# Same-engine ordering of the Vector engine's work in the GAT edge pass (`gat_edges`)

A Trainium2 kernel in raw Bass, reviewed for correctness before it was run.

## The reference

~~~python
import numpy as np
import jax
import jax.numpy as jnp
def _softmax(x, axis=-1):
    return jax.nn.softmax(x, axis=axis)
def _gelu(x):
    return jax.nn.gelu(x, approximate=True)
def _silu(x):
    return jax.nn.silu(x)
def _sigmoid(x):
    return jax.nn.sigmoid(x)
def _layernorm(x, axis=-1, eps=1e-05):
    m = jnp.mean(x, axis=axis, keepdims=True)
    v = jnp.var(x, axis=axis, keepdims=True)
    return (x - m) / jnp.sqrt(v + eps)
def _scatter_add(tgt, idx, src, axis=0):
    return tgt.at[idx].add(src)
def _segment_sum(src, seg, n):
    return jax.ops.segment_sum(src, seg, n)
kernel_name = 'mk_gnn_preln_d2_gnn_r8_1206c7'
def setup_inputs(seed: int=0):
    np.random.seed(seed)
    _w = jnp.asarray
    def _rec_inputs():
        import jax
        import jax.numpy as jnp
        _gk = jax.random.key(seed)
        x = -0.0003713 + 1 * jax.random.normal(jax.random.fold_in(_gk, 1), (12500, 256), jnp.float32)
        src = jax.random.randint(jax.random.fold_in(_gk, 2), (200000,), 0, 12500, jnp.int32)
        dst = jax.random.randint(jax.random.fold_in(_gk, 3), (200000,), 0, 12500, jnp.int32)
        _o = jnp.argsort(dst, stable=True)
        src = src[_o]
        dst = dst[_o]
        edge_attr_16 = -0.000153872 + 1.00011 * jax.random.normal(jax.random.fold_in(_gk, 12), (200000, 16), jnp.float32)
        edge_attr_4 = 0.0007022 + 0.999661 * jax.random.normal(jax.random.fold_in(_gk, 13), (200000, 4), jnp.float32)
        return (x, src, dst, edge_attr_16, edge_attr_4)
    x, src, dst, edge_attr_16, edge_attr_4 = _rec_inputs()
    def _L0_gnn_setup():
        import jax, jax.numpy as jnp
        import numpy as np
        N, E, C, R, HID = (6250, 62500, 64, 16, 64)
        key = jax.random.key(seed)
        ks = jax.random.split(key, 24)
        g = lambda k, shape, s=1.0: jax.random.normal(k, shape, dtype=jnp.float32) * s
        cs = C ** (-0.5)
        inp = {'h': g(ks[0], (N, 4 * C)), 'edge_index': jax.random.randint(ks[1], (2, E), 0, N), 'edge_sh': g(ks[2], (E, 4)), 'edge_rbf': g(ks[3], (E, R)), 'W_up0': g(ks[4], (C, C), cs), 'W_up1': g(ks[5], (C, C), cs), 'M1': g(ks[6], (R, HID), R ** (-0.5)), 'M2': g(ks[7], (HID, HID), HID ** (-0.5)), 'M3': g(ks[8], (HID, HID), HID ** (-0.5)), 'M4': g(ks[9], (HID, 4 * C), HID ** (-0.5)), 'W_lin0': g(ks[10], (C, C), cs), 'W_lin1': g(ks[11], (C, C), cs), 'Wsc0': g(ks[12], (C, C), cs), 'Wsc1': g(ks[13], (C, C), cs), 'Wc0': g(ks[14], (C, 5)), 'Wc1': g(ks[15], (C, 4)), 'WB0': g(ks[16], (C, C), cs), 'WB1': g(ks[17], (C, C), cs), 'gamma0': jnp.ones((C,), jnp.float32), 'beta0': jnp.zeros((C,), jnp.float32), 'gamma1': jnp.ones((C,), jnp.float32)}
        return inp
    _L0_gnn_all = _L0_gnn_setup()
    _L0_gnn_in = {k: v for k, v in _L0_gnn_all.items() if k in ('W_up0', 'W_up1', 'M1', 'M2', 'M3', 'M4', 'W_lin0', 'W_lin1', 'Wsc0', 'Wsc1', 'Wc0', 'Wc1', 'WB0', 'WB1', 'gamma0', 'beta0', 'gamma1')}
    del _L0_gnn_all
    def _L1_gnn_setup():
        import jax, jax.numpy as jnp
        import numpy as np
        N_NODES = 6250
        N_EDGES = 100000
        IN_FEATS = 256
        OUT_FEATS = 64
        HEADS = 4
        NEG_SLOPE = 0.2
        W_SCALE = 0.05
        def gat_layer(h, src, dst, W, al, ar, b):
            H, F = al.shape
            n = h.shape[0]
            feat = (h @ W).reshape(n, H, F)
            el = jnp.sum(feat * al[None], axis=-1)
            er = jnp.sum(feat * ar[None], axis=-1)
            e = jax.nn.leaky_relu(el[src] + er[dst], NEG_SLOPE)
            m = jax.ops.segment_max(e, dst, num_segments=n)
            ex = jnp.exp(e - m[dst])
            denom = jax.ops.segment_sum(ex, dst, num_segments=n)
            a = ex / denom[dst]
            msg = feat[src] * a[:, :, None]
            out = jax.ops.segment_sum(msg, dst, num_segments=n)
            out = out + b.reshape(1, H, F)
            out = jax.nn.elu(out)
            return out.reshape(n, H * F)
        key = jax.random.key(seed)
        ks = jax.random.split(key, 12)
        h = jax.random.normal(ks[0], (N_NODES, IN_FEATS), dtype=jnp.float32)
        src = jax.random.randint(ks[1], (N_EDGES,), 0, N_NODES, dtype=jnp.int32)
        dst = jax.random.randint(ks[2], (N_EDGES,), 0, N_NODES, dtype=jnp.int32)
        W1 = jax.random.normal(ks[3], (IN_FEATS, HEADS * OUT_FEATS), dtype=jnp.float32) * W_SCALE
        al1 = jax.random.normal(ks[4], (HEADS, OUT_FEATS), dtype=jnp.float32) * W_SCALE
        ar1 = jax.random.normal(ks[5], (HEADS, OUT_FEATS), dtype=jnp.float32) * W_SCALE
        b1 = jnp.zeros((HEADS * OUT_FEATS,), dtype=jnp.float32)
        W2 = jax.random.normal(ks[6], (HEADS * OUT_FEATS, HEADS * OUT_FEATS), dtype=jnp.float32) * W_SCALE
        al2 = jax.random.normal(ks[7], (HEADS, OUT_FEATS), dtype=jnp.float32) * W_SCALE
        ar2 = jax.random.normal(ks[8], (HEADS, OUT_FEATS), dtype=jnp.float32) * W_SCALE
        b2 = jnp.zeros((HEADS * OUT_FEATS,), dtype=jnp.float32)
        return {'h': h, 'src': src, 'dst': dst, 'W1': W1, 'al1': al1, 'ar1': ar1, 'b1': b1, 'W2': W2, 'al2': al2, 'ar2': ar2, 'b2': b2}
    _L1_gnn_all = _L1_gnn_setup()
    _L1_gnn_in = {k: v for k, v in _L1_gnn_all.items() if k in ('W1', 'al1', 'ar1', 'b1', 'W2', 'al2', 'ar2', 'b2')}
    del _L1_gnn_all
    return {'x': x, 'src': src, 'dst': dst, 'edge_attr_16': edge_attr_16, 'edge_attr_4': edge_attr_4, 'L0_gnn_W_up0': _L0_gnn_in['W_up0'], 'L0_gnn_W_up1': _L0_gnn_in['W_up1'], 'L0_gnn_M1': _L0_gnn_in['M1'], 'L0_gnn_M2': _L0_gnn_in['M2'], 'L0_gnn_M3': _L0_gnn_in['M3'], 'L0_gnn_M4': _L0_gnn_in['M4'], 'L0_gnn_W_lin0': _L0_gnn_in['W_lin0'], 'L0_gnn_W_lin1': _L0_gnn_in['W_lin1'], 'L0_gnn_Wsc0': _L0_gnn_in['Wsc0'], 'L0_gnn_Wsc1': _L0_gnn_in['Wsc1'], 'L0_gnn_Wc0': _L0_gnn_in['Wc0'], 'L0_gnn_Wc1': _L0_gnn_in['Wc1'], 'L0_gnn_WB0': _L0_gnn_in['WB0'], 'L0_gnn_WB1': _L0_gnn_in['WB1'], 'L0_gnn_gamma0': _L0_gnn_in['gamma0'], 'L0_gnn_beta0': _L0_gnn_in['beta0'], 'L0_gnn_gamma1': _L0_gnn_in['gamma1'], 'L1_gnn_W1': _L1_gnn_in['W1'], 'L1_gnn_al1': _L1_gnn_in['al1'], 'L1_gnn_ar1': _L1_gnn_in['ar1'], 'L1_gnn_b1': _L1_gnn_in['b1'], 'L1_gnn_W2': _L1_gnn_in['W2'], 'L1_gnn_al2': _L1_gnn_in['al2'], 'L1_gnn_ar2': _L1_gnn_in['ar2'], 'L1_gnn_b2': _L1_gnn_in['b2']}
def reference(x, src, dst, edge_attr_16, edge_attr_4, L0_gnn_W_up0, L0_gnn_W_up1, L0_gnn_M1, L0_gnn_M2, L0_gnn_M3, L0_gnn_M4, L0_gnn_W_lin0, L0_gnn_W_lin1, L0_gnn_Wsc0, L0_gnn_Wsc1, L0_gnn_Wc0, L0_gnn_Wc1, L0_gnn_WB0, L0_gnn_WB1, L0_gnn_gamma0, L0_gnn_beta0, L0_gnn_gamma1, L1_gnn_W1, L1_gnn_al1, L1_gnn_ar1, L1_gnn_b1, L1_gnn_W2, L1_gnn_al2, L1_gnn_ar2, L1_gnn_b2):
    import jax
    import jax.numpy as jnp
    def _L0_gnn_ref(h, edge_index, edge_sh, edge_rbf, W_up0, W_up1, M1, M2, M3, M4, W_lin0, W_lin1, Wsc0, Wsc1, Wc0, Wc1, WB0, WB1, gamma0, beta0, gamma1):
        import jax, jax.numpy as jnp
        import numpy as np
        N, E, C, R, HID = (6250, 62500, 64, 16, 64)
        n = h.shape[0]
        h0 = h[:, :C]
        h1 = h[:, C:].reshape(n, C, 3)
        up0 = h0 @ W_up0
        up1 = jnp.einsum('ncx,cd->ndx', h1, W_up1)
        r = jax.nn.silu(edge_rbf @ M1)
        r = jax.nn.silu(r @ M2)
        r = jax.nn.silu(r @ M3)
        tpw = (r @ M4).reshape(-1, 4, C)
        snd, rcv = (edge_index[0], edge_index[1])
        x0 = up0[snd]
        x1 = up1[snd]
        sh0 = edge_sh[:, 0]
        sh1 = edge_sh[:, 1:]
        inv3 = 1.0 / jnp.sqrt(jnp.float32(3.0))
        m0e = tpw[:, 0] * x0 * sh0[:, None] + tpw[:, 3] * jnp.einsum('ecx,ex->ec', x1, sh1) * inv3
        m1e = tpw[:, 1][:, :, None] * x0[:, :, None] * sh1[:, None, :] + tpw[:, 2][:, :, None] * x1 * sh0[:, None, None]
        msg0 = jax.ops.segment_sum(m0e, rcv, num_segments=n)
        msg1 = jax.ops.segment_sum(m1e, rcv, num_segments=n)
        A0 = msg0 @ W_lin0
        A1 = jnp.einsum('ncx,cd->ndx', msg1, W_lin1)
        sc0 = h0 @ Wsc0
        sc1 = jnp.einsum('ncx,cd->ndx', h1, Wsc1)
        vv = jnp.sum(A1 * A1, -1)
        B0 = Wc0[:, 0] * A0 + Wc0[:, 1] * A0 * A0 + Wc0[:, 2] * vv + Wc0[:, 3] * A0 ** 3 + Wc0[:, 4] * A0 * vv
        B1 = (Wc1[:, 0] + Wc1[:, 1] * A0 + Wc1[:, 2] * A0 * A0 + Wc1[:, 3] * vv)[..., None] * A1
        o0 = B0 @ WB0 + sc0
        o1 = jnp.einsum('ncx,cd->ndx', B1, WB1) + sc1
        eps = jnp.float32(1e-05)
        mu = jnp.mean(o0, 0)
        xc = o0 - mu
        var = jnp.mean(xc * xc, 0)
        n0 = xc * jax.lax.rsqrt(var + eps) * gamma0 + beta0
        nrm1 = jnp.mean(jnp.sum(o1 * o1, -1) / 3.0, 0)
        n1 = o1 * (jax.lax.rsqrt(nrm1 + eps) * gamma1)[None, :, None]
        return jnp.concatenate([n0, n1.reshape(n, 3 * C)], -1)
    def _L1_gnn_ref(h, src, dst, W1, al1, ar1, b1, W2, al2, ar2, b2):
        import jax, jax.numpy as jnp
        import numpy as np
        N_NODES = 6250
        N_EDGES = 100000
        IN_FEATS = 256
        OUT_FEATS = 64
        HEADS = 4
        NEG_SLOPE = 0.2
        W_SCALE = 0.05
        def gat_layer(h, src, dst, W, al, ar, b):
            H, F = al.shape
            n = h.shape[0]
            feat = (h @ W).reshape(n, H, F)
            el = jnp.sum(feat * al[None], axis=-1)
            er = jnp.sum(feat * ar[None], axis=-1)
            e = jax.nn.leaky_relu(el[src] + er[dst], NEG_SLOPE)
            m = jax.ops.segment_max(e, dst, num_segments=n)
            ex = jnp.exp(e - m[dst])
            denom = jax.ops.segment_sum(ex, dst, num_segments=n)
            a = ex / denom[dst]
            msg = feat[src] * a[:, :, None]
            out = jax.ops.segment_sum(msg, dst, num_segments=n)
            out = out + b.reshape(1, H, F)
            out = jax.nn.elu(out)
            return out.reshape(n, H * F)
        h = gat_layer(h, src, dst, W1, al1, ar1, b1)
        h = gat_layer(h, src, dst, W2, al2, ar2, b2)
        return h
    edge_index = jnp.stack([src, dst])
    h = jnp.maximum(_layernorm(x, axis=-1), 0.0)
    x = x + _L0_gnn_ref(h, edge_index, edge_attr_4, edge_attr_16, L0_gnn_W_up0, L0_gnn_W_up1, L0_gnn_M1, L0_gnn_M2, L0_gnn_M3, L0_gnn_M4, L0_gnn_W_lin0, L0_gnn_W_lin1, L0_gnn_Wsc0, L0_gnn_Wsc1, L0_gnn_Wc0, L0_gnn_Wc1, L0_gnn_WB0, L0_gnn_WB1, L0_gnn_gamma0, L0_gnn_beta0, L0_gnn_gamma1)
    h = jnp.maximum(_layernorm(x, axis=-1), 0.0)
    x = x + _L1_gnn_ref(h, src, dst, L1_gnn_W1, L1_gnn_al1, L1_gnn_ar1, L1_gnn_b1, L1_gnn_W2, L1_gnn_al2, L1_gnn_ar2, L1_gnn_b2)
    return x
_drawn_inputs = setup_inputs
def setup_inputs(seed=0):
    import zlib
    import numpy as np
    out = dict(_drawn_inputs(seed))
    spreads = {'L0_gnn_gamma0': (1.0, 0.2),
     'L0_gnn_beta0': (0.0, 0.1),
     'L0_gnn_gamma1': (1.0, 0.2),
     'L1_gnn_b1': (0.0, 0.1),
     'L1_gnn_b2': (0.0, 0.1)}
    factors = {'L1_gnn_al1': 8.0, 'L1_gnn_ar1': 60.555, 'L1_gnn_al2': 64.0, 'L1_gnn_ar2': 196.394}
    for name, (base, spread) in spreads.items():
        noise = np.random.default_rng([zlib.crc32(name.encode()), seed]).standard_normal(out[name].shape)
        drawn = base * np.exp(spread * noise) if base else spread * noise
        out[name] = jnp.asarray(drawn.astype(out[name].dtype))
    for name, factor in factors.items():
        out[name] = (out[name] * factor).astype(out[name].dtype)
    return out
~~~

## The kernel before

This version passed the check below.

Parts that the change does not touch are left out, as marked.

~~~python
from contextlib import ExitStack
import numpy as np
import concourse.bass as bass
from concourse import mybir
F32, I32, BF16 = mybir.dt.float32, mybir.dt.int32, mybir.dt.bfloat16
ALU, ACT = mybir.AluOpType, mybir.ActivationFunctionType
X = mybir.AxisListType.X
P = 128
N, E, C, H, HID, R = 12500, 200000, 64, 4, 64, 16
D = 4 * C
NT = -(-N // P)
NP_ = NT * P
NPAIR = NT // 2
NQUAD = -(-NT // 4)
VALID = N - (NT - 1) * P
HALF = 4 * P
SBT = 32
SB = -(-E // (SBT * P))
T = SB * SBT
EP = T * P
TG = 14
TP = T // TG
CH = EP // P
CE = -(-E // P)
EC = P * CE
LAST = CE - (SB - 1) * SBT
ENDS = [(SB - 2, 0, 16), (SB - 2, 16, SBT)] + [(SB - 1, t, min(t + m, LAST)) for t, m in ((0, 15), (15, 17)) if t < LAST]
FILLED = min(8, CE - (T - 8))
GR = D + 2 * H
FR = D + H
SPARE = 4
BIG = 1.0e30
SKIP = float(1 << 22)
EPS = 1e-5
# ... lines 35 to 58 left out
def program(nc, a, out):
# ... lines 60 to 62 left out
    with top:
# ... lines 64 to 67 left out
        def sb(ctx, name, shape, dt=F32):
            return ctx.enter_context(nc.sbuf_tensor(unique(name), shape, dt))
        def pb(ctx, name, shape, dt=F32):
            return ctx.enter_context(nc.psum_tensor(unique(name), shape, dt))
        def sem(name):
            q.sems.append(nc.alloc_semaphore(name=unique(name)))
            return q.sems[-1]
        def dram(name, shape, dt=F32):
            return nc.dram_tensor(name, shape, dt, kind="Internal").ap()
# ... lines 77 to 130 left out
def head(nc, q):
    a, sb, pb = q.a, q.sb, q.pb
    line = a["dst_line"]
    B, XB, EB = 3, 5, 4
    LAG = 6
    with ExitStack() as c:
# ... lines 137 to 174 left out
        with nc.Block(no_gpsimd_drain=True) as block:
            @block.vector
            def _(eng):
                def flags():
# ... lines 179 to 192 left out
                    for j, v in enumerate((hi, lo)):
                        made["oh"] = dv.up(eng.tensor_tensor(oh[:, j, :, :], bc(v[:, :], 2, [TP, TG, P]),
                                                             bc(q.iota_f[:TP, :], 1, [TP, TG, P]), ALU.is_equal))
                    eng.wait_ge(dv.sem, made["pos"])
                    n = dv.up(eng.tensor_tensor(pos[:, :, :], pos[:, :, :], bc(q.iota_f[:TP, :], 1, [TP, TG, P]), ALU.mult))
                    eng.wait_ge(dv.sem, n)
                    made["lp"] = dv.up(eng.tensor_tensor_scan(flat(lp), flat(same), flat(pos), 0.0, ALU.mult, ALU.add))
                def counts():
# ... lines 201 to 206 left out
                    eng.wait_ge(dv.sem, f)
                    eng.wait_ge(dv.sem, made["lp"])
                    made["fi"] = dv.up(eng.tensor_tensor(fi[:, :].unsqueeze(2), fi[:, :].unsqueeze(2), lp[:, :, 0:1], ALU.add))
                    made["link"] = dv.up(eng.tensor_scalar(link[:, :], link[:, :], -SKIP, SKIP, ALU.mult, ALU.add))
                    made["whole"] = dv.up(eng.tensor_copy(same[:, :, :], bc(wh[:, :], 2, [TP, TG, P])))
                    eng.wait_ge(s_pre, 1)
                    k = dv.up(eng.tensor_scalar(cum[:, :], cum[:, :], pre[:, 0:1], None, ALU.add))
                    eng.wait_ge(dv.sem, made["link"])
                    eng.tensor_copy(q.head_idx[:, :], fi[:, :])
                    f = dv.up(eng.tensor_tensor(fi[:, :], fi[:, :], link[:, :], ALU.add))
# ... lines 217 to 240 left out
                def normed(i):
# ... lines 242 to 250 left out
                    ins.then_inc(s_z, 1)
                def before(i):
                    here = slice(2 * i, 2 * i + 2)
                    if i == 0:
# ... lines 255 to 259 left out
                    eng.wait_ge(dv.sem, n)
                    eng.tensor_reduce(q.upto[:, here], le[:, i % 2, :, :], X, ALU.add).then_inc(s_le, 1)
                eng.memset(q.eps_c[:, :], EPS).then_inc(s_wz, 1)
                eng.memset(wup[:, :, :], 0.0).then_inc(s_wz, 1)
# ... lines 264 to 272 left out
                for i in range(NPAIR):
# ... lines 274 to 282 left out
                    for j in range(compared(i - 1), compared(i)):
                        before(j)
                eng.wait_ge(dv.sem, made["lay"][-1])
            @block.gpsimd
            def _(eng):
                eng.iota(ii[:, :], pattern=[[1, P]], base=0, channel_multiplier=0).then_inc(s_io, 1)
                n = own.up(eng.memset(q.ident[:, :], 0.0))
                eng.wait_ge(own.sem, n)
                eng.affine_select(out=q.ident[:, :], in_=q.ident[:, :], compare_op=ALU.not_equal, fill=1.0, base=0,
                                  pattern=[[-1, P]], channel_multiplier=1).then_inc(s_id, 1)
                n = own.up(eng.memset(q.upper[:, :], 1.0))
                eng.wait_ge(own.sem, n)
                eng.affine_select(out=q.upper[:, :], in_=q.upper[:, :], compare_op=ALU.is_gt, fill=0.0, base=0,
                                  pattern=[[1, P]], channel_multiplier=-1).then_inc(s_up, 1)
# ... lines 297 to 300 left out
                eng.wait_ge(s_nid, 1)
                eng.wait_ge(dv.sem, made["cut_idx"])
                for i in range(NPAIR):
                    if i >= EB:
# ... lines 305 to 346 left out
            def _(eng):
                def histogram():
                    eng.wait_ge(dv.sem, made["oh"])
                    for g in range(TG):
                        ins = eng.matmul(hist[:, :], oh[:, 0, g, :], oh[:, 1, g, :], start=g == 0, stop=g == TG - 1)
                    ins.then_inc(s_hist, 1)
                def prefix():
                    eng.wait_ge(s_up, 1)
                    eng.wait_ge(dv.sem, made["cum"])
                    eng.matmul(pre[:, :], q.upper[:, :], cum[:, P - 1:P], start=True, stop=True).then_inc(s_pre, 1)
                    eng.wait_ge(dv.sem, made["cut"])
                    eng.transpose(hist[:, :], cum[:, :], q.ident[:, :]).then_inc(s_cumT, 1)
                def laid(n):
                    src, dst, g0 = lay[n]
                    eng.wait_ge(dv.sem, max(made["lp"] if src is lp else made["whole"], made["lay"][n - 2] if n > 1 else 0))
                    for g in range(g0, min(g0 + 4, TG)):
                        ins = eng.transpose(ps[n % 2][:, g % 4, 0:TP], src[:, g, :], q.ident[:TP, :TP])
# ... lines 364 to 414 left out
def layer0_edges(nc, q):
    a, sb, pb = q.a, q.sb, q.pb
    B = 4
    K = 2 * B
    BOTH = 3
    with ExitStack() as c:
# ... lines 421 to 461 left out
        radial = {1: 1, 2: 2, 4: 3, 5: 4, 6: 5, 8: 6}
        def over(eng, body):
            with eng.Fori(0, SB - 1) as i:
                body(i, False)
            body(SB - 1, True)
        with nc.Block() as block:
            @block.sync
            def _(eng):
# ... lines 470 to 473 left out
                def harmonics(i, g):
                    eng.dma_start(sh[:, g, :, :].rearrange("p t k -> p (t k)"), a["sh"][i * B + g, :, :]).then_inc(s_sh[g].sem, 16)
                def body(i, last):
                    for k in range(1, K + 1):
                        eng.wait_ge(s_ev.sem, s_ev.at(i, k - 1))
# ... lines 479 to 511 left out
            def _(eng):
                def body(i, last):
                    for k in range(1, K + 1):
                        eng.wait_ge(s_use.sem, s_use.at(i, k, back=1))
                        eng.nop(nofuse=True)
                        for j in range(filled(last, k)):
                            eng.indirect_dma_start(out=gb[:, group(k), half(k) + j, 0:4, :].rearrange("p a c -> p (a c)"), out_offset=None,
                                                   in_=q.table0[:, :],
                                                   in_offset=bass.IndirectOffsetOnAxis(ap=q.src[:, (i * K + k - 1) * 4 + j:(i * K + k - 1) * 4 + j + 1], axis=0)).then_inc(s_g[k - 1].sem, 16)
                for i in range(SB):
                    body(i, i == SB - 1)
            @block.tensor
            def _(eng):
# ... lines 525 to 539 left out
                def sums(i, k):
# ... lines 541 to 543 left out
                    for j in range(4):
                        parted = [msg[:, k % 4, j, :, :]] if j < BOTH else [msg[:, k % 4, j, :, :], tmp[:, k % 4, j, :, :]]
                        for y in parted:
                            ins = eng.matmul(po[:, j, :], sel[:, k % 4, j, :], y.rearrange("p a c -> p (a c)"), start=y is parted[0], stop=y is parted[-1])
                    ins.then_inc(s_sum.sem, 1)
                eng.wait_ge(s_m4, 1)
                eng.wait_ge(s_at[0].sem, 16)
# ... lines 551 to 557 left out
                first_layer(1)
                def body(i, last):
                    for k in range(1, K + 1):
                        if not (last and k == K):
# ... lines 562 to 580 left out
            def _(eng):
# ... lines 582 to 591 left out
                def choose(i, k):
                    eng.wait_ge(s_sq.sem, s_sq.at(i, k))
                    eng.wait_ge(s_sum.sem, s_sum.at(i, k - 4))
                    eng.activation(sel[:, k % 4, :, :], sq[:, 4 * (k % 2):4 * (k % 2) + 4, :], ACT.Relu, scale=-1.0, bias=1.0).then_inc(s_sel.sem, 1)
                def scaled(i, k):
# ... lines 597 to 601 left out
                def evac(i, k):
                    eng.wait_ge(s_sum.sem, s_sum.at(i, k))
                    eng.wait_ge(s_st[k % 4].sem, s_st[k % 4].at(i, k // 4))
                    eng.activation(ost[:, k % 4, :, :], po[:, :, :], ACT.Copy).then_inc(s_ev.sem, 1)
# ... lines 606 to 611 left out
                scaled(0, 1)
                def body(i, last):
                    for k in range(1, K + 1):
                        if not (last and k == K):
# ... lines 616 to 628 left out
            def _(eng):
# ... lines 630 to 646 left out
                def dot_products(i, k, last):
                    rows, factors = tiles(k)
                    n = filled(last, k)
                    if n > 0:
                        eng.wait_ge(s_g[k - 1].sem, s_g[k - 1].at(i, n))
                    if k % 2 == 1:
                        eng.wait_ge(s_sh[group(k)].sem, s_sh[group(k)].at(i))
# ... lines 654 to 656 left out
                def dot_second(k):
                    qd = tiles(k)[0][:, :, 4, :]
                    return eng.tensor_tensor(qd, qd, dots[:, k % 2, :, 2, :], ALU.add)
                def body(i, last):
                    for k in range(1, K + 1):
                        b, n = k % 4, 4 * (k - 1)
# ... lines 663 to 671 left out
                        total(i, k - 1)
                        eng.wait_ge(s_sum.sem, s_sum.at(i, k - 4))
                        eng.wait_ge(dv.sem, dv.at(i, n + 1))
                        eng.tensor_tensor(msg[:, b, :, 1:4, :], bc(w[:, :, 1, :], 2, [P, 4, 3, C]), s1, ALU.mult)
# ... lines 676 to 681 left out
                        eng.wait_ge(dv.sem, dv.at(i, n))
                        eng.tensor_tensor(both, rows[:, :, 0::4, :], w[:, :, 0::3, :], ALU.mult).then_inc(s_use.sem, 1)
                        if ahead:
                            eng.wait_ge(dv.sem, dv.at(i, n + 3))
# ... lines 686 to 693 left out
def stitch(nc, q):
    a, sb, pb = q.a, q.sb, q.pb
    CK, W = T // 4, SBT + 1
    with ExitStack() as c:
# ... lines 698 to 722 left out
        with nc.Block(no_gpsimd_drain=True) as block:
# ... lines 724 to 745 left out
            def _(eng):
# ... lines 747 to 749 left out
                def segments(n):
# ... lines 751 to 762 left out
                    elif n == 2:
                        eng.tensor_scalar(adds[:, :, 0, 1:], along, BIG, -BIG, ALU.mult, ALU.add).then_inc(s_copy, 1)
                    elif n == 3:
                        eng.tensor_scalar(backs[:, :, 0, 1:], along[:, :, ::-1], BIG, -BIG, ALU.mult, ALU.add).then_inc(s_copy, 1)
                    elif n == 4:
                        eng.tensor_copy(base[:, :], q.chunk_at[:, :])
                        eng.tensor_scalar(after[:, :], q.samep[:, 0:1], -SKIP, SKIP, ALU.mult, ALU.add)
                        eng.tensor_tensor_scan(lead[:, 1:], q.samep[:, 1:CE], q.samep[:, 1:CE], 1.0, ALU.mult, ALU.mult).then_inc(s_seg, 1)
                    elif n == 5:
                        eng.wait_ge(s_seg, 2)
                        eng.tensor_tensor(q.chunk_link[:, :], q.samep[:, 0:1].to_broadcast([P, H]), lead[:, CE - 1:CE].to_broadcast([P, H]), ALU.mult)
                        eng.tensor_reduce(first[:, :], lead[:, :], X, ALU.add).then_inc(s_seg, 1)
                    else:
                        eng.wait_ge(s_seg, 3)
# ... lines 777 to 819 left out
                def joined(x, gs):
# ... lines 821 to 823 left out
                    if x == 0:
                        eng.wait_ge(s_hd, 16 * TG)
                    eng.tensor_tensor(rows, rows, src.rearrange("p (g j) c -> p g (j c)", j=2), ALU.add).then_inc(s_fin, 1)
                counted()
                for n in range(7):
# ... lines 829 to 892 left out
def chunk_stitch(nc, q, name):
    sb, pb = q.sb, q.pb
    with ExitStack() as c:
# ... lines 896 to 911 left out
        AL, FH, FC = range(3)
        with nc.Block(no_gpsimd_drain=True) as block:
# ... lines 914 to 924 left out
            def _(eng):
# ... lines 926 to 931 left out
                eng.wait_ge(dv.sem, n)
                eng.tensor_tensor_scan(cm[:, 1:], add_w[:, :], pm[:H, 0:P], -BIG, ALU.add, ALU.max).then_inc(s_cm, 1)
                eng.wait_ge(s_cm, 1)
                n = dv.up(eng.tensor_tensor(gm[:, :], cm[:, 0:P], cm[:, 1:], ALU.subtract))
# ... lines 936 to 1002 left out
def layer0_update(nc, q):
    a, sb, pb = q.a, q.sb, q.pb
    RB = 3
    with ExitStack() as c:
# ... lines 1007 to 1030 left out
        with nc.Block() as block:
            @block.sync
            def _(eng):
# ... lines 1034 to 1041 left out
                for g in range(NQUAD):
# ... lines 1043 to 1047 left out
                    if g in (4, 14):
                        if g > 4:
                            eng.wait_ge(s_we, 2)
                        eng.dma_start(alr[:, :], a["L1_gnn_al1" if g == 4 else "L1_gnn_ar1"].rearrange("h c -> (h c)").partition_broadcast(P)).then_inc(s_gw, 16)
                for g in range(RB):
                    eng.wait_ge(s_pG, max(y for y in range(NQUAD) if y % RB == g) + 1)
                    eng.dma_start(q.x[g][:, :, :], nodes(a["x"], g)).then_inc(s_x, 16)
                eng.wait_ge(s_x, 48)
# ... lines 1056 to 1213 left out
def layer0_norm_and_gat_nodes(nc, q):
    a, sb, pb = q.a, q.sb, q.pb
    B = 3
    with ExitStack() as c:
# ... lines 1218 to 1235 left out
        with nc.Block(no_gpsimd_drain=True) as block:
            @block.sync
            def _(eng):
# ... lines 1239 to 1241 left out
                for g in range(NQUAD + 2):
# ... lines 1243 to 1249 left out
                    if g > 1:
                        y = g - 2
                        eng.wait_ge(s_f, y + 1)
                        eng.dma_start(nodes(q.table1, y), f[y % 2][:, 0:size(y), 0:FR]).then_inc(s_tab[y % 2], 16)
                        eng.dma_start(nodes(q.er_d, y), f[y % 2][:, 0:size(y), FR:GR]).then_inc(s_tab[y % 2], 16)
                for b in range(B):
                    eng.wait_ge(s_x1[b], 16 * times(NQUAD - 1 - b, B))
# ... lines 1257 to 1366 left out
def gat_output(nc, q, n):
    a, sb, pb = q.a, q.sb, q.pb
    B, F = 4, 3
    with ExitStack() as c:
        rows = [sb(c, f"rows{b}", [P, 4, GR]) for b in range(B)]
        v = [sb(c, f"v{b}", [P, 4, D]) for b in range(B)]
        XB = n
# ... lines 1374 to 1396 left out
        with nc.Block(no_gpsimd_drain=n == 1) as block:
            @block.sync
            def _(eng):
                if n == 1:
# ... lines 1401 to 1404 left out
                    for g in range(NQUAD):
                        eng.wait_ge(s_f, g + 1)
                        eng.dma_start(nodes(q.table1, g), f[g % F][:, 0:size(g), 0:FR]).then_inc(s_tab[g % F], 16)
                        eng.dma_start(nodes(q.er_d, g), f[g % F][:, 0:size(g), FR:GR]).then_inc(s_tab[g % F], 16)
                    for b in range(F):
                        eng.wait_ge(s_tab[b], 32 * ((NQUAD - b + F - 1) // F))
# ... lines 1411 to 1421 left out
            def _(eng):
                def gather(g):
                    if g >= B:
                        eng.wait_ge(s_v, g - B + 1)
                    for i, t in enumerate(tiles_of(g)):
                        eng.indirect_dma_start(out=rows[g % B][:, i, :], out_offset=None, in_=q.sums1_x,
                                               in_offset=col(q.row_idx, t)).then_inc(s_row[g % B], 16)
                def scatter(g):
                    eng.wait_ge(s_f, g + 1)
                    for i, t in enumerate(tiles_of(g)):
                        eng.indirect_dma_start(out=q.er_start, out_offset=col(q.first_idx, t), in_=f[g % F][:, i, FR:GR],
                                               in_offset=None, bounds_check=EP - 1, oob_is_err=False).then_inc(s_sc[g % F], 16)
                for g in range(3):
# ... lines 1435 to 1446 left out
            def _(eng):
                def scaled(g):
                    m, r, o = size(g), rows[g % B], v[g % B]
                    w = rd[:, g % 2, 0:m, :]
                    eng.wait_ge(s_row[g % B], moved(g, B))
# ... lines 1452 to 1461 left out
                def elu(g):
                    m, o, e = size(g), v[g % B], ex[g % XB]
                    eng.wait_ge(s_ex, g + 1)
                    if n == 1:
                        eng.scalar_tensor_tensor(o[:, 0:m, :], e[:, 0:m, :], -1.0, o[:, 0:m, :], ALU.add, ALU.max).then_inc(s_u, 1)
                    else:
                        k = dv.up(eng.scalar_tensor_tensor(e[:, 0:m, :], e[:, 0:m, :], -1.0, o[:, 0:m, :], ALU.add, ALU.max))
                        eng.wait_ge(s_x1[g % B], 16 * times(g, B))
                        eng.wait_ge(dv.sem, k)
# ... lines 1471 to 1536 left out
                        ins.then_inc(s_pF, 1)
                    eng.wait_ge(s_we, 2)
                    for g in range(NQUAD + 1):
                        if g > 0:
                            features(g - 1)
                        if g < NQUAD:
                            turned(g)
def gat_edges(nc, q, n):
    a, sb, pb = q.a, q.sb, q.pb
    NQ, B, W = SBT // 4, 3, SBT + 1
    LOOPS = (SB - 2) // B
    SPAN = 224
    SPANS = -(-CE // SPAN)
    with ExitStack() as c:
        held = sb(c, f"held{n}", [P, H, CE])
        ini = sb(c, f"ini{n}", [P, H])
        ix = sb(c, f"ix_g{n}", [P, CE], I32)
        gb = sb(c, f"gb_g{n}", [P, B, SBT, GR])
        ch = gb[:, B - 1, :, :].rearrange("p t f -> p (t f)")[:, 0:CE * H]
        ee, dn = (sb(c, f"{x}{n}", [P, H, W]) for x in ("ee", "dn"))
        fs, mm_, ww = (pb(c, f"{x}{n}", [P, H, W]) for x in ("fs", "mm_", "ww"))
        wv = [pb(c, f"wv{k}_{n}", [P, 4, D]) for k in range(2)]
        same = sb(c, f"same_g{n}", [P, SBT])
        end_masks = [[sb(c, f"end_{y}{x}_{n}", [P, H * (t1 - t0 + 1)], BF16) for y in ("add", "back", "mul")] for x, (_, t0, t1) in enumerate(ENDS)]
        acc = sb(c, f"acc_g{n}", [P, D])
        nm = lambda x: f"{x}_g{n}"
        s_ini, s_ch, s_held, s_none = (q.sem(nm(x)) for x in ("ini", "ch", "held", "none"))
        s_ix = [q.sem(nm(f"ix{x}")) for x in range(2)]
        s_g = [Signal(q.sem(nm(f"g{p}")), per=SBT, inc=16) for p in range(B)]
        s_ge = [q.sem(nm(f"ge{x}")) for x in range(len(ENDS))]
        s_d = Signal(q.sem(nm("d")))
        s_w = Signal(q.sem(nm("w")))
        s_den = Signal(q.sem(nm("den")))
        s_seg = Signal(q.sem(nm("seg")), ahead=1)
        s_sum = Signal(q.sem(nm("sum")), per=NQ, ahead=2)
        s_st = [Signal(q.sem(nm(f"st{p}")), inc=16, ahead=1) for p in range(B)]
        s_dv = q.sem(nm("dv"))
        s_mask = q.sem(nm("mask"))
        out_v = q.sums1.rearrange("(p e) c -> p e c", p=P)
        quads = lambda t0, t1: [slice(t, min(t + 4, t1)) for t in range(t0, t1, 4)]
        stores = lambda x, t0, t1: [(ts, k + 1) for k, ts in enumerate(quads(t0, t1))] if x == len(ENDS) - 1 else [(slice(t0, t1), len(quads(t0, t1)))]
        summed = lambda x: s_sum.at(SB - 2, 0) + sum(len(quads(t0, t1)) for _, t0, t1 in ENDS[:x])
        line = lambda y, m: y[:, :, :].rearrange("p h t -> p (h t)")[:, 0:H * (m + 1)]
        heads = lambda y, m: line(y, m).rearrange("p (h t) -> p h t", h=H)
        assert SB % B == 1 and B == 3
        with nc.Block(no_gpsimd_drain=True) as block:
            @block.sync
            def _(eng):
                def body(s, p):
                    eng.wait_ge(s_seg.sem, s_seg.at(s))
                    eng.wait_ge(s_sum.sem, s_sum.at(s))
                    eng.dma_start(out_v[:, s * SBT:(s + 1) * SBT, :], gb[:, p, :, :]).then_inc(s_st[p].sem, 16)
                def end(x, s, t0, t1):
                    eng.wait_ge(s_seg.sem, s_seg.at(SB - 2 + x))
                    for ts, done in stores(x, t0, t1):
                        eng.wait_ge(s_sum.sem, summed(x) + done)
                        eng.dma_start(out_v[:, s * SBT + ts.start:s * SBT + ts.stop, :], gb[:, s % B, ts, :]).then_inc(s_st[s % B].sem, 16)
                for s in s_st:
                    eng.sem_inc(s.sem, s.base)
                for x, ts in enumerate((slice(0, SBT), slice(SBT, CE))):
                    eng.dma_start(ix[:, ts], a["src_chunks"][:, ts]).then_inc(s_ix[x], 16)
                eng.dma_start(ch, q.er_start[0:EC, :].rearrange("(p e) h -> p (e h)", p=P)).then_inc(s_ch, 16)
                eng.dma_start(q.sums1_x[EC:, 0:D], a[f"L1_gnn_b{n}"].unsqueeze(0).to_broadcast([EP + 1 - EC, D])).then_inc(s_none, 16)
                eng.dma_start(q.sums1_x[EC:EP, D:GR].rearrange("(p r) c -> p r c", p=P), bc(q.unit[:, :], 1, [P, (EP - EC) // P, GR - D])).then_inc(s_none, 16)
                eng.dma_start(q.sums1_x[EP:, D:GR], q.unit[0:1, :]).then_inc(s_none, 16)
                for s in range(SB - 2):
                    body(s, s % B)
                for x, e in enumerate(ENDS):
                    end(x, *e)
                for p in range(B):
                    eng.wait_ge(s_st[p].sem, s_st[p].base + 16 * (sum(1 for s in range(SB - 2) if s % B == p)
                                                                 + sum(len(stores(x, t0, t1)) for x, (s, t0, t1) in enumerate(ENDS) if s % B == p)))
                eng.wait_ge(s_none, 48)
            @block.gpsimd
            def _(eng):
                def rows(s, j, p, signal):
                    eng.indirect_dma_start(out=gb[:, p, j, 0:FR], out_offset=None, in_=q.table1[:, :],
                                           in_offset=bass.IndirectOffsetOnAxis(ap=ix[:, s * SBT + j:s * SBT + j + 1], axis=0)).then_inc(signal, 16)
                def free(s, i, p):
                    if p == B - 1:
                        eng.wait_ge(s_held, H * SPANS)
                    if s < 2:
                        eng.wait_ge(s_ix[s], 16)
                    eng.wait_ge(s_st[p].sem, s_st[p].at(i, back=1))
                    eng.wait_ge(s_sum.sem, s_sum.at(s, 1, back=2))
                eng.indirect_dma_start(out=ini[:, :], out_offset=None, in_=q.er_d, in_offset=col(q.chunk_node, 0)).then_inc(s_ini, 16)
                for s in range(SB - 2):
                    free(s, s // B, s % B)
                    for j in range(SBT):
                        rows(s, j, s % B, s_g[s % B].sem)
                for x, (s, t0, t1) in enumerate(ENDS):
                    if t0 == 0:
                        free(s, s // B, s % B)
                    for j in range(t0, t1):
                        rows(s, j, s % B, s_ge[x])
            @block.scalar
            def _(eng):
                def body(s, p, t0, t1):
                    m = t1 - t0
                    eng.wait_ge(s_d.sem, s_d.at(s))
                    eng.activation(heads(ww, m), heads(ee, m), ACT.Exp).then_inc(s_w.sem, 1)
                    eng.wait_ge(s_den.sem, s_den.at(s))
                    for k, y in enumerate((dn, mm_)):
                        ins = eng.activation(gb[:, p, t0:t1, D + k * H:D + (k + 1) * H], heads(y, m)[:, :, 1:].rearrange("p h t -> p t h"), ACT.Copy)
                    ins.then_inc(s_seg.sem, 1)
                eng.sem_inc(s_seg.sem, s_seg.base)
                with eng.Fori(0, LOOPS) as i:
                    for p in range(B):
                        body(i * B + p, p, 0, SBT)
                for p in range(B - 1):
                    body(LOOPS * B + p, p, 0, SBT)
                for x, (s, t0, t1) in enumerate(ENDS):
                    body(SB - 2 + x, s % B, t0, t1)
            @block.vector
            def _(eng):
                def body(s, p, t0, t1, first, masks, arrived, before, behind, m_before):
                    m = t1 - t0
                    made = 0
                    def own(ins):
                        nonlocal made
                        made += 1
                        ins.then_inc(s_dv, 1)
                        return made
                    def after(k):
                        eng.wait_ge(s_dv, k)
                    rows = gb[:, p, :, :]
                    here = bass.ds(first, m)
                    add_m, back_m, mul_m = masks
                    lead = lambda y: heads(y, m)[:, :, 0:1]
                    carry = lambda y: heads(y, m_before)[:, :, m_before:m_before + 1]
                    x = heads(ee, m)[:, :, 1:]
                    eng.wait_ge(s_sum.sem, before)
                    eng.nop(nofuse=True)
                    eng.sem_clear(s_dv)
                    eng.tensor_copy(same[:, 0:m], q.samep[:, here])
                    eng.wait_ge(s_seg.sem, s_seg.at(s, back=1))
                    eng.tensor_copy(lead(ee), carry(mm_))
                    eng.wait_ge(*arrived)
                    k_el = own(eng.tensor_tensor(x, rows[:, t0:t1, D:FR].rearrange("p t h -> p h t"), held[:, :, here], ALU.add))
                    after(k_el)
                    k_el = own(eng.scalar_tensor_tensor(x, x, 0.2, x, ALU.mult, ALU.max))
                    after(k_el)
                    k_fs = own(eng.tensor_tensor_scan(line(fs, m), add_m, line(ee, m), -BIG, ALU.add, ALU.max))
                    after(k_fs)
                    k_mm = own(eng.tensor_tensor_scan(line(mm_, m)[:, ::-1], back_m, line(fs, m)[:, ::-1], -BIG, ALU.add, ALU.max))
                    after(k_mm)
                    eng.tensor_tensor(heads(ee, m), heads(ee, m), heads(mm_, m), ALU.subtract).then_inc(s_d.sem, 1)
                    eng.wait_ge(s_w.sem, s_w.at(s))
                    eng.tensor_tensor(acc[:, :].rearrange("p (h c) -> p h c", c=C), behind.rearrange("p (h c) -> p h c", c=C),
                                      lead(ww).to_broadcast([P, H, C]), ALU.mult)
                    def weighted(k):
                        n = min(4, m - 4 * k)
                        f = rows[:, t0 + 4 * k:t0 + 4 * k + n, 0:D].rearrange("p t (h c) -> p t h c", c=C)
                        w = heads(ww, m)[:, :, 1 + 4 * k:1 + 4 * k + n].rearrange("p h t -> p t h")
                        return eng.tensor_tensor(wv[k % 2][:, 0:n, :].rearrange("p t (h c) -> p t h c", c=C), f, bc(w, 3, [P, n, H, C]), ALU.mult)
                    k_w = own(weighted(0))
                    after(k_w)
                    k_dn = own(eng.tensor_tensor(lead(ww), lead(ww), carry(dn), ALU.mult))
                    after(k_dn)
                    eng.tensor_tensor_scan(line(dn, m), mul_m, line(ww, m), 0.0, ALU.mult, ALU.add).then_inc(s_den.sem, 1)
                    k_row = k_w
                    for t in range(m):
                        k, j = divmod(t, 4)
                        row = acc[:, :] if t == 0 else rows[:, t0 + t - 1, 0:D]
                        after(k_row)
                        ins = eng.scalar_tensor_tensor(rows[:, t0 + t, 0:D], row, same[:, t:t + 1], wv[k % 2][:, j, :], ALU.mult, ALU.add)
                        if t == m - 1:
                            ins.then_inc(s_sum.sem, min(2, len(quads(t0, t1))))
                        else:
                            k_row = own(ins)
                        if j == 0 and 4 * (k + 1) < m:
                            if k == 0:
                                weighted(1)
                            else:
                                weighted(k + 1).then_inc(s_sum.sem, 1)
                eng.sem_inc(s_sum.sem, s_sum.base)
                eng.memset(gb[:, B - 1, SBT - 1, 0:D], 0.0)
                eng.memset(dn[:, :, :], 0.0)
                eng.memset(mm_[:, :, :], -BIG)
                for masks, (s, t0, t1) in zip(end_masks, ENDS):
                    m = t1 - t0
                    add, back, mul = (y[:, :].rearrange("p (h t) -> p h t", h=H) for y in masks)
                    flags = q.samep[:, s * SBT + t0:s * SBT + t1]
                    eng.memset(add[:, :, 0:1], -BIG).then_inc(s_mask, 1)
                    eng.memset(back[:, :, 0:1], -BIG).then_inc(s_mask, 1)
                    eng.memset(mul[:, :, 0:1], 0.0).then_inc(s_mask, 1)
                    eng.tensor_copy(mul[:, :, 1:], bc(flags, 1, [P, H, m])).then_inc(s_mask, 1)
                    eng.tensor_scalar(add[:, :, 1:], bc(flags, 1, [P, H, m]), BIG, -BIG, ALU.mult, ALU.add).then_inc(s_mask, 1)
                    eng.tensor_scalar(back[:, :, 1:], bc(flags[:, ::-1], 1, [P, H, m]), BIG, -BIG, ALU.mult, ALU.add).then_inc(s_mask, 1)
                eng.wait_ge(s_ini, 16)
                eng.wait_ge(s_ch, 16)
                for x, e0 in enumerate(range(0, CE, SPAN)):
                    es = slice(e0, min(e0 + SPAN, CE))
                    for h in range(H):
                        first = ini[:, h:h + 1] if x == 0 else held[:, h, e0 - 1:e0]
                        if x > 0:
                            eng.wait_ge(s_held, (x - 1) * H + h + 1)
                        eng.tensor_tensor_scan(held[:, h, es], q.samep[:, es], ch.rearrange("p (e h) -> p e h", h=H)[:, es, h], first, ALU.mult, ALU.add).then_inc(s_held, 1)
                eng.wait_ge(s_held, H * SPANS)
                def whole(i, p):
                    s = i * B + p
                    body(s, p, 0, SBT, s * SBT, [y[:, bass.ds(s * (H * W), H * W)] for y in (q.seg_add, q.seg_back, q.seg_mul)],
                         (s_g[p].sem, s_g[p].at(i)), s_sum.at(s, 0), gb[:, (p - 1) % B, SBT - 1, 0:D], SBT)
                with eng.Fori(0, LOOPS) as i:
                    for p in range(B):
                        whole(i, p)
                for p in range(B - 1):
                    whole(LOOPS, p)
                eng.wait_ge(s_mask, 6 * len(ENDS))
                for x, (s, t0, t1) in enumerate(ENDS):
                    p = s % B
                    body(SB - 2 + x, p, t0, t1, s * SBT + t0, [y[:, :] for y in end_masks[x]],
                         (s_ge[x], 16 * (t1 - t0)), summed(x),
                         gb[:, p, t0 - 1, 0:D] if t0 else gb[:, (p - 1) % B, SBT - 1, 0:D], ENDS[x - 1][2] - ENDS[x - 1][1] if x else SBT)
def kernel(**inputs):
    import numpy as _np
    import concourse.bacc as _bacc
    from concourse import mybir as _mybir
    from concourse.bass_utils import run_bass_kernel_spmd as _run
    by_plane = lambda y: _np.concatenate([y[:, :C], y[:, C:].reshape(-1, C, 3).transpose(0, 2, 1).reshape(-1, 3 * C)], axis=1)
    x = by_plane(_np.asarray(inputs["x"]))
    src, dst = _np.asarray(inputs["src"]), _np.asarray(inputs["dst"])
    pad = EP - E
    srcp = _np.concatenate([src, _np.zeros(pad + SPARE * 1024, src.dtype)])
    dstp = _np.concatenate([dst, _np.full(pad, N, dst.dtype)])
    rbf = _np.concatenate([_np.asarray(inputs["edge_attr_16"]), _np.zeros((pad + SPARE * 1024, R), _np.float32)])
    sh = _np.concatenate([_np.asarray(inputs["edge_attr_4"]), _np.zeros((pad + SPARE * 1024, 4), _np.float32)])
    arrays = {
        "x": _np.concatenate([x, _np.zeros((NP_ - N, D), x.dtype)]),
        "src_tiles": srcp[:EP].reshape(T, P).T,
        "src_chunks": _np.concatenate([srcp[:EC].reshape(P, CE), _np.zeros((P, CH - CE + 2 * SBT), src.dtype)], axis=1),
        "dst_rows": dstp.reshape(T, P),
        "dst_line": _np.concatenate([_np.full(1, -1, dst.dtype), dstp, _np.full(1, -2, dst.dtype)]),
        "rbf": rbf.reshape(-1, 2, 2, 2, 2 * P, R).transpose(0, 1, 3, 5, 2, 4).reshape(-1, 4 * R, HALF),
        "sh": sh.reshape(EP // 1024 + SPARE, 8, P, 4).transpose(0, 2, 1, 3).reshape(-1, P, 32),
    }
    for k, v in inputs.items():
        if k[:2] in ("L0", "L1"):
            arrays[k] = _np.asarray(v)
    arrays["L1_gnn_W1"] = by_plane(arrays["L1_gnn_W1"].T).T
    arrays = {k: _np.ascontiguousarray(v) for k, v in arrays.items()}
    nc = _bacc.Bacc("TRN2", target_bir_lowering=False, num_devices=1)
    a = {k: nc.dram_tensor("in_" + k, v.shape, _mybir.dt.from_np(v.dtype), kind="ExternalInput").ap() for k, v in arrays.items()}
    out = nc.dram_tensor("out", (NP_, D), F32, kind="ExternalOutput").ap()
    program(nc, a, out)
    r = _run(nc, [{"in_" + k: v for k, v in arrays.items()}], core_ids=[0])
    return r.results[0]["out"][:N]
~~~

## The change

The Vector engine's body in `gat_edges` ordered its own dependent instructions by counting on a private semaphore, `s_dv`, which had to be waited out and cleared at the start of each superblock. The new version drops that semaphore and puts an explicit `eng.drain()` wherever one Vector instruction needs the result of an earlier one. Signals to the Scalar, Sync and GpSimd engines stay as they were. The aim is a simpler body with no semaphore clear, no wait on `s_sum` by its own producer, and no private count to maintain.

~~~diff
--- before.py
+++ after.py
@@ -1569,9 +1569,8 @@
         s_den = Signal(q.sem(nm("den")))
         s_seg = Signal(q.sem(nm("seg")), ahead=1)
         s_sum = Signal(q.sem(nm("sum")), per=NQ, ahead=2)
         s_st = [Signal(q.sem(nm(f"st{p}")), inc=16, ahead=1) for p in range(B)]
-        s_dv = q.sem(nm("dv"))
         s_mask = q.sem(nm("mask"))
         out_v = q.sums1.rearrange("(p e) c -> p e c", p=P)
         quads = lambda t0, t1: [slice(t, min(t + 4, t1)) for t in range(t0, t1, 4)]
         stores = lambda x, t0, t1: [(ts, k + 1) for k, ts in enumerate(quads(t0, t1))] if x == len(ENDS) - 1 else [(slice(t0, t1), len(quads(t0, t1)))]
@@ -1648,39 +1647,29 @@
                 for x, (s, t0, t1) in enumerate(ENDS):
                     body(SB - 2 + x, s % B, t0, t1)
             @block.vector
             def _(eng):
-                def body(s, p, t0, t1, first, masks, arrived, before, behind, m_before):
+                def body(s, p, t0, t1, first, masks, arrived, behind, m_before):
                     m = t1 - t0
-                    made = 0
-                    def own(ins):
-                        nonlocal made
-                        made += 1
-                        ins.then_inc(s_dv, 1)
-                        return made
-                    def after(k):
-                        eng.wait_ge(s_dv, k)
                     rows = gb[:, p, :, :]
                     here = bass.ds(first, m)
                     add_m, back_m, mul_m = masks
                     lead = lambda y: heads(y, m)[:, :, 0:1]
                     carry = lambda y: heads(y, m_before)[:, :, m_before:m_before + 1]
                     x = heads(ee, m)[:, :, 1:]
-                    eng.wait_ge(s_sum.sem, before)
-                    eng.nop(nofuse=True)
-                    eng.sem_clear(s_dv)
+                    eng.drain()
                     eng.tensor_copy(same[:, 0:m], q.samep[:, here])
                     eng.wait_ge(s_seg.sem, s_seg.at(s, back=1))
                     eng.tensor_copy(lead(ee), carry(mm_))
                     eng.wait_ge(*arrived)
-                    k_el = own(eng.tensor_tensor(x, rows[:, t0:t1, D:FR].rearrange("p t h -> p h t"), held[:, :, here], ALU.add))
-                    after(k_el)
-                    k_el = own(eng.scalar_tensor_tensor(x, x, 0.2, x, ALU.mult, ALU.max))
-                    after(k_el)
-                    k_fs = own(eng.tensor_tensor_scan(line(fs, m), add_m, line(ee, m), -BIG, ALU.add, ALU.max))
-                    after(k_fs)
-                    k_mm = own(eng.tensor_tensor_scan(line(mm_, m)[:, ::-1], back_m, line(fs, m)[:, ::-1], -BIG, ALU.add, ALU.max))
-                    after(k_mm)
+                    eng.tensor_tensor(x, rows[:, t0:t1, D:FR].rearrange("p t h -> p h t"), held[:, :, here], ALU.add)
+                    eng.drain()
+                    eng.scalar_tensor_tensor(x, x, 0.2, x, ALU.mult, ALU.max)
+                    eng.drain()
+                    eng.tensor_tensor_scan(line(fs, m), add_m, line(ee, m), -BIG, ALU.add, ALU.max)
+                    eng.drain()
+                    eng.tensor_tensor_scan(line(mm_, m)[:, ::-1], back_m, line(fs, m)[:, ::-1], -BIG, ALU.add, ALU.max)
+                    eng.drain()
                     eng.tensor_tensor(heads(ee, m), heads(ee, m), heads(mm_, m), ALU.subtract).then_inc(s_d.sem, 1)
                     eng.wait_ge(s_w.sem, s_w.at(s))
                     eng.tensor_tensor(acc[:, :].rearrange("p (h c) -> p h c", c=C), behind.rearrange("p (h c) -> p h c", c=C),
                                       lead(ww).to_broadcast([P, H, C]), ALU.mult)
@@ -1688,23 +1677,20 @@
                         n = min(4, m - 4 * k)
                         f = rows[:, t0 + 4 * k:t0 + 4 * k + n, 0:D].rearrange("p t (h c) -> p t h c", c=C)
                         w = heads(ww, m)[:, :, 1 + 4 * k:1 + 4 * k + n].rearrange("p h t -> p t h")
                         return eng.tensor_tensor(wv[k % 2][:, 0:n, :].rearrange("p t (h c) -> p t h c", c=C), f, bc(w, 3, [P, n, H, C]), ALU.mult)
-                    k_w = own(weighted(0))
-                    after(k_w)
-                    k_dn = own(eng.tensor_tensor(lead(ww), lead(ww), carry(dn), ALU.mult))
-                    after(k_dn)
+                    weighted(0)
+                    eng.drain()
+                    eng.tensor_tensor(lead(ww), lead(ww), carry(dn), ALU.mult)
+                    eng.drain()
                     eng.tensor_tensor_scan(line(dn, m), mul_m, line(ww, m), 0.0, ALU.mult, ALU.add).then_inc(s_den.sem, 1)
-                    k_row = k_w
                     for t in range(m):
                         k, j = divmod(t, 4)
                         row = acc[:, :] if t == 0 else rows[:, t0 + t - 1, 0:D]
-                        after(k_row)
+                        eng.drain()
                         ins = eng.scalar_tensor_tensor(rows[:, t0 + t, 0:D], row, same[:, t:t + 1], wv[k % 2][:, j, :], ALU.mult, ALU.add)
                         if t == m - 1:
                             ins.then_inc(s_sum.sem, min(2, len(quads(t0, t1))))
-                        else:
-                            k_row = own(ins)
                         if j == 0 and 4 * (k + 1) < m:
                             if k == 0:
                                 weighted(1)
                             else:
@@ -1735,9 +1721,9 @@
                 eng.wait_ge(s_held, H * SPANS)
                 def whole(i, p):
                     s = i * B + p
                     body(s, p, 0, SBT, s * SBT, [y[:, bass.ds(s * (H * W), H * W)] for y in (q.seg_add, q.seg_back, q.seg_mul)],
-                         (s_g[p].sem, s_g[p].at(i)), s_sum.at(s, 0), gb[:, (p - 1) % B, SBT - 1, 0:D], SBT)
+                         (s_g[p].sem, s_g[p].at(i)), gb[:, (p - 1) % B, SBT - 1, 0:D], SBT)
                 with eng.Fori(0, LOOPS) as i:
                     for p in range(B):
                         whole(i, p)
                 for p in range(B - 1):
@@ -1745,9 +1731,9 @@
                 eng.wait_ge(s_mask, 6 * len(ENDS))
                 for x, (s, t0, t1) in enumerate(ENDS):
                     p = s % B
                     body(SB - 2 + x, p, t0, t1, s * SBT + t0, [y[:, :] for y in end_masks[x]],
-                         (s_ge[x], 16 * (t1 - t0)), summed(x),
+                         (s_ge[x], 16 * (t1 - t0)),
                          gb[:, p, t0 - 1, 0:D] if t0 else gb[:, (p - 1) % B, SBT - 1, 0:D], ENDS[x - 1][2] - ENDS[x - 1][1] if x else SBT)
 def kernel(**inputs):
     import numpy as _np
     import concourse.bacc as _bacc
~~~

## The check

The check is the build for the chip, then a run in the instruction-level simulator with its race detector on. The run must end, and the outputs must be finite and agree with the reference within bounds. The ways it can end:

A. it passes
B. a data race: two accesses to the same memory (SBUF, PSUM or DRAM) that nothing orders, a PSUM bank conflict among them
C. a semaphore race: a wait that different increments can meet, or an increment or clear that is not ordered with a wait and can change what the wait sees
D. deadlock or hang: instructions wait on each other for ever, whether the build finds the cycle, the simulator stops, or the run times out
E. NaN or inf turns up in an output or on the way
F. wrong values: finite, but they differ from the reference by more than the check allows
G. a read of memory that was never written or still holds another tile's data, or an access out of bounds
H. the build refuses the kernel: no space, an operand or instruction that the hardware rules do not allow, or a check of the builder such as low-precision accumulation
I. the chip stops the program with an error

## The review, before the run

**What a drain must replace.** The old fences were waits on increments made by the Vector engine itself: `s_dv`, and `s_sum` through `before`. Both have only Vector producers, so no cross-engine edge is lost. The Trainium skill's "PSUM — Partial Sum Buffer" page says a drain waits for the engine to go fully idle, which is at least as strong as waiting on one earlier instruction.

**Body start.** `eng.drain()` replaces the `s_sum` wait. It covers:
- the last row instruction of the previous body;
- the old reads of `same`, `acc` and `wv`;
- on the first trip, the memsets of `gb`, `dn` and `mm_`.

`tensor_copy(lead(ee), carry(mm_))` still waits on `s_seg.at(s, back=1)`, so the Scalar copy out of `mm_` is finished before the Vector engine uses that bank.

**Score chain.** The lead copy and the `x` add write disjoint columns of `ee`, so no fence is needed between them. A drain then stands before each of:
- the leaky-ReLU step;
- the scan into `fs`;
- the reverse scan into `mm_`;
- the subtraction.

The subtraction raises `s_d`. Scalar overwrites `ww` only after that, when all `ww` reads of the previous body have been drained.

**Denominator chain.** `acc` and `weighted(0)` read `ww`. A drain precedes the in-place `lead(ww)` product, and a second one precedes the `dn` scan. Scalar's earlier read of `dn` is closed by the `s_seg` wait.

**Row chain.** Each `t` drains before the `scalar_tensor_tensor`, so row `t-1`, `acc`, `same` and `wv[k % 2]` are complete. `weighted(k + 1)` follows row `4k` with no drain, but it writes the other `wv` buffer. That buffer's last reader is row `4k-1`, drained before row `4k`. It reads input rows from `4k+4` on, which are not yet overwritten. Its first consumer is row `4k+4`, four drains later.

**Counts on `s_sum`.** A full body has eight quads: `weighted(2)` to `weighted(7)` give 6 and the last row gives 2, total 8 = `NQ`. With `CE` = 1563 and `LAST` = 27, the ends have lengths 16, 16, 15 and 12. Their totals are 4, 4, 4 and 3, equal to `len(quads(t0, t1))`. Sync's partial stores in the last end still hold: the `weighted(2)` increment comes after the drain that finished row 3, so quad 0 is complete. The final +2 releases quads 1 and 2.

**Gather reuse of `gb`.** `free` waits for the store of superblock `s-3` and for the first `s_sum` count of `s-2`. That count comes from `weighted(2)`, several drains after `acc` read `behind`. It still covers that read.

**Other semaphores.** `s_d`, `s_w`, `s_den`, `s_seg`, `s_g`, `s_ge` and `s_st` keep the same producers, increments and waits. Removing `sem_clear(s_dv)` removes a clear rather than adding one. No new waits are added, so no new cycle can form.

**Leftover names.** `s_dv`, `own`, `after`, `made`, `k_row` and `before` have no remaining use in `gat_edges`. Both callers of `body` drop the same positional argument, and `summed` is still used by Sync.

**Banks, operands and numerics.** Allocation is unchanged: `fs`, `mm_` and `ww` take one bank each and each `wv` takes two, 7 of 8. No operand or arithmetic expression changes, so values, out-of-bounds reads and NaN risk stay as in the passing version.

**Least trusted place.** The whole change rests on the race detector taking a bare `drain()` as a completion fence for the same engine's reads and writes. The "VectorE: DVE Perf Modes" page warns that the automatic per-op pipeline flush is not a visibility fence. It treats an explicit DRAIN instruction separately, as something that orders later Vector instructions. If the detector ignored it, the first report would be a race on `ee` between the add and the leaky-ReLU step. The `nc.Block(no_gpsimd_drain=True)` option suggests block ends themselves use drains, which supports its being modelled.

Chances: A 0.87, B 0.07, C 0.01, D 0.01, E 0.005, F 0.01, G 0.005, H 0.015, I 0.005.

Forecast: A

## The result

The version passed the check. It also gave the right result on a Trainium2 chip.

## Why

**What was removed.** `s_dv` and the `before` wait at the start of the body were the Vector engine waiting on its own increments. Every `s_sum` increment in `gat_edges` also comes from the Vector engine. No other engine waited on `s_dv`. So the change had to replace only same-engine ordering, and each dependent pair of Vector instructions in `body` now has an `eng.drain()` between its two instructions. The detector accepted this in the run, and the chip gave the right result.

**Score chain.** The add writes `x`, a view of `ee`. The leaky-ReLU step rewrites it in place, the scan reads `line(ee, m)`, and the reverse scan reads `line(fs, m)[:, ::-1]`. A drain stands before each step and before the subtraction. Without one, for instance before the leaky-ReLU step, the add and its reader would have nothing between them. Program order cannot be relied on there: other dependent Vector pairs with no semaphore between them were measured reading stale data on trn2.

**Start of the body.** `tensor_copy(same[:, 0:m], q.samep[:, here])` overwrites the flag that the last row instruction of the previous body, where that body is no longer than this one, reads as `same[:, t:t + 1]`. The old wait on `before` closed this, and the first `eng.drain()` closes it now. The same drain lets `weighted(1)` overwrite `wv[1]`, which rows 28 to 31 of a full body read last.

**Row chain and the two `wv` buffers.** Each row after the first reads `rows[:, t0 + t - 1, 0:D]`, and the first reads `acc`, so a drain stands before every `t`. `weighted(k + 1)` is issued after row `4k` with no drain of its own. It writes `wv[(k + 1) % 2]`, whose last reader, row `4k - 1`, was drained before row `4k`. It reads rows from `4k + 4` on, which no instruction has overwritten yet. Had that call moved ahead of the drain at `t = 4k`, it could overwrite `wv` under row `4k - 1`.

**Counts seen by Sync and GpSimd.** A full body still gives six increments from `weighted(2)` to `weighted(7)` and two from the last row: 8, equal to `NQ`. `CE` is 1563 and `LAST` is 27, so the ends are 16, 16, 15 and 12 rows long. They give 4, 4, 4 and 3. In the last end, `weighted(2)` follows the drain that finishes row 3, so the store of quad 0 is safe. The last row releases the other two quads. If the last-row signal had been dropped along with `own(ins)`, Sync's waits would have come up short.

**Denominator chain.** The drain after `weighted(0)` also covers the read of `lead(ww)` that forms `acc`, before `lead(ww)` is rewritten. The next drain covers the product before the scan into `dn`. Scalar's earlier copy out of `dn` is closed by the wait on `s_seg.at(s, back=1)`.

**What stays open.** The printed runs are a pass before and a pass after. No version with a drain left out was run, so which drains are necessary rests on reading. Some are stronger than the waits they replace. At `t = 0` the old code waited only for `weighted(0)`, while the drain now also waits for the `dn` scan, which the row instruction does not use. No timing is shown.

## On a chip

A simulator pass alone leaves open whether a drain on the silicon makes a Vector instruction's writes visible to the next Vector instruction. The Trainium skill's "PSUM — Partial Sum Buffer" page says that a drain waits for the engine to go fully idle, and this version also gave the right result on a Trainium2 chip. That result is not a count of repeated runs, and a rare ordering fault on other runs is not excluded by anything shown.

## The review in hindsight

The forecast was right. Two steps decided it: "Both have only Vector producers, so no cross-engine edge is lost", and then a walk along each dependent pair to find the drain between its two instructions. The places without a drain, chiefly `weighted(k + 1)` after row `4k`, were worked out with row numbers. The end lengths 16, 16, 15 and 12 were counted against `len(quads(t0, t1))`.

One argument was weak. The review said that `nc.Block(no_gpsimd_drain=True)` "supports its being modelled". A flag about the GpSimd drain at a block's end says nothing of how the race detector treats a Vector drain in the middle of a body. That point was an assumption, which the review itself named as the least trusted; the run settled it, not the flag.

## What to carry to other kernels

When self-waits are replaced by drains, first check that every removed wait was met only by increments from that same engine's own compute or `sem_inc` instructions, and that no other engine waits on a removed semaphore; a drain does not stand in for a signal that another engine gives or waits on. Then list each dependent pair on the engine, reuse of scratch buffers across bodies included, and find the drain between the two. Where a compute instruction carries a signal without a drain of its own, check that the engine's own compute work that it announces was issued before it. Recount the increments that share lines with the removed ones.
